# A change to a kernel

A Trainium2 kernel in raw Bass. Each change is traced through the code before it is run; then its result is given, and at the end why.

## The inputs

From the reference program:

~~~python
kernel_name = 'mk_gnn_resnorm_d2_gnn_r8_f70c3b'
~~~

The reference program's inputs, by name, type and shape:

~~~text
x: float32 [1250, 512]
src: int32 [21250]
dst: int32 [21250]
node_vec1: float32 [1250, 1]
L0_gnn_W1: float32 [512, 1024]
L0_gnn_b1: float32 [1024]
L0_gnn_W2: float32 [1024, 512]
L0_gnn_b2: float32 [512]
L0_gnn_eps: float32 [1]
L1_gnn_f_w1: float32 [64, 16]
L1_gnn_f_b1: float32 [16]
L1_gnn_f_w2: float32 [16, 16]
L1_gnn_f_b2: float32 [16]
L1_gnn_s1_w: float32 [4, 16, 512]
L1_gnn_s1_b: float32 [4, 512]
L1_gnn_b1_w: float32 [4, 16, 512]
L1_gnn_b1_b: float32 [4, 512]
L1_gnn_wq: float32 [4, 512, 512]
L1_gnn_bq: float32 [4, 512]
L1_gnn_wk: float32 [4, 512, 512]
L1_gnn_bk: float32 [4, 512]
L1_gnn_wv: float32 [4, 512, 512]
L1_gnn_bv: float32 [4, 512]
L1_gnn_wo: float32 [4, 512, 512]
L1_gnn_bo: float32 [4, 512]
L1_gnn_s2_w: float32 [4, 16, 512]
L1_gnn_s2_b: float32 [4, 512]
L1_gnn_b2_w: float32 [4, 16, 512]
L1_gnn_b2_b: float32 [4, 512]
L1_gnn_m_w1: float32 [4, 512, 512]
L1_gnn_m_b1: float32 [4, 512]
L1_gnn_m_w2: float32 [4, 512, 512]
L1_gnn_m_b2: float32 [4, 512]
~~~

## The kernel

This version passes the check below. Parts that the changes do not touch are left out, as marked.

~~~python
from contextlib import ExitStack
import numpy as np
import concourse.bass as bass
from concourse import mybir
ALU = mybir.AluOpType
ACT = mybir.ActivationFunctionType
AX = mybir.AxisListType
F32 = mybir.dt.float32
F32R = mybir.dt.float32r
BF16 = mybir.dt.bfloat16
F16 = mybir.dt.float16
I32 = mybir.dt.int32
P = 128
N = 1250
D = 512
# ... lines 16 to 19 left out
KD = D // P
NT = -(-N // P)
NP = NT * P
ET = 125
NE = E // ET
# ... lines 25 to 29 left out
BANK = 512
ROUND = 12582912.0
TWO_PI = (6.28125, 0.0019353071693331003, 1.0253131677018246e-11)
GROUPS = [(0, 512), (512, 512), (1024, N - 1024)]
# ... lines 34 to 56 left out
def turned_and_dense(product, dense, weights):
    jobs = []
    for i in range(NT + 1):
        mine = [(product, i, 0)] if i < NT else []
# ... lines 61 to 95 left out
    def __init__(self, jobs, before=None):
        self.jobs, self.products, self.before = jobs, [], before
        first = before.next_bank if before else 0
        self.made, self.act_out, self.dve_out, self.bank = {}, {}, {}, {}
        made, act, dve = before.end if before else (0, 0, 0)
        for kind, a, b in jobs:
# ... lines 102 to 123 left out
def gnn_kernel(nc, x_in, src, dst, noise, W1, b1, W2, b2, eps0, f_w1, f_b1, f_w2, f_b2, s1_w, s1_b,
# ... lines 125 to 159 left out
    x_first = nc.dram_tensor("x_first", (NT * P, D), F32, kind="Internal").ap()
    mask_dram = nc.dram_tensor("mask_dram", (NT, P, NP), F32, kind="Internal").ap()
    with ExitStack() as ctx:
        def sb(name, shape, dt=F32):
            return ctx.enter_context(nc.sbuf_tensor(name, shape, dt))
        def sem(name):
            return ctx.enter_context(nc.semaphore(name))
        ident_r = sb("ident", [P, P], F32R)
        ident = ident_r[:].bitcast(F32)
        freq = sb("freq", [32, 2])
        stat6 = sb("stat6", [P, NT, 6])
        mv = sb("mv", [P, NT, 2])
        rstd = sb("rstd", [P, NT])
        ve = sb("ve", [P, NT])
        half = sb("half", [P, 1])
        minus_one = sb("minus_one", [P, 1])
# ... lines 176 to 185 stand in the diff
        sb("slab", [P, sum(n for _, n in SLAB) // 4 + 8])
        offset = {}
        for name, size in SLAB:
            offset[name] = base
            base += size
# ... lines 191 to 197 stand in the diff
        v_low = at("x", 5120, "v_low", [P, NT, D], F32R)
        v_sum = at("x", 5120, "v_sum", [P, NT, D])
        yT = at("yp", 0, "yT", [P, 2, KD, NP], F32R)
        pT = at("yp", 0, "pT", [P, 2, NT + NT // 2, 2 * P], F32R)
        masks = [at("y", 0, "mask_y", [P, NP]), at("w", 0, "mask_w", [P, NP])] + [
            at("yp", 30720 + 5120 * n, f"mask_{n}", [P, NP]) for n in range(2)]
        q_parts = at("q_parts", 0, "q_parts", [P, 2, 2, 2 * P], F32R)
        w = at("w", 0, "w", [P, 2, 2, KD, D], F32R)
        w_raw = at("w", 0, "w_raw", [P, 2, 2, KD, D])
# ... lines 207 to 217 left out
        def turn_bank(half, R):
            return ps_flat[:, (3 + 2 * half) * BANK:(3 + 2 * half) * BANK + NT // 2 * P].rearrange("p (t r) -> p t r", r=P)[:, :, 0:R]
        def sums(gh, wd):
            return ps[:, 7, gh % 2 * 2 * P:gh % 2 * 2 * P + wd]
        def turned_places(gh, half):
# ... lines 223 to 230 stand in the diff
        phase = at("yp", 20480, "phase", [64, 2, N])
        xT = at("q", 0, "xT", [P, KD, N])
        x_high = at("w", 0, "x_high", [P, NT, D], F32R)
        x_low = at("x", 0, "x_low", [P, NT, D], F32R)
        mask_out = at("yp", 20480, "mask_out", [P, 2, NP])
        mask_log = at("yp", 30720, "mask_log", [P, 2, NP])
        hidden = at("kh", 0, "hidden", [P, H1 // P, N])
        w1_l0 = at("w", 20480, "w1_l0", [P, KD, H1])
        w2_l0 = at("w", 0, "w2_l0", [P, H1 // P, D])
        x1 = at("v", 0, "x1", [P, NT, D])
# ... lines 241 to 253 left out
        edge_of_i = at("yp", 24672, "edge_of_i", [NT, 2], I32)
        earlier = at("yp", 24704, "earlier", [NT, NT])
        rel = at("v", 0, "rel", [NT, 3, NE])
        emb = at("v", 0, "emb", [64, KD, N])
# ... lines 258 to 267 stand in the diff
        bounds_ready, bounds_turned = sem("bounds_ready"), sem("bounds_turned")
        dv = sem("dve_step")
        hot_ready, hot_used = sem("hot_ready"), sem("hot_used")
        gap_ready, dst_hot_ready, minus_dst_ready = sem("dst_gap_ready"), sem("dst_hot_ready"), sem("minus_dst_ready")
        counts_out = sem("counts_out")
        cond_dve, cond_act = sem("cond_dve"), sem("cond_act")
        made = sem("product_made")
        act_out, dve_out = sem("copied_by_scalar"), sem("copied_by_vector")
        stat_s, mv_ready, rstd_ready, ve_s, biased = (
            sem("stats_made"), sem("mean_var_ready"), sem("rstd_ready"), sem("ve"), sem("bias_added"))
        x_high_done, x_split, x_whole = sem("x_high"), sem("x_split"), sem("x_whole_again")
# ... lines 279 to 285 stand in the diff
        bv_in, bo_in, mb2_in = sem("bv_in"), sem("bo_in"), sem("m_b2_in")
        film_hi, film_ready = sem("film_high"), sem("film_ready")
        q_high, q_ready = sem("q_high"), sem("q_ready")
        o_high, o_ready = sem("o_high"), sem("o_ready")
        h_high, h_ready = sem("h_high"), sem("h_ready")
        scored, masked, negm_s, exp_done = sem("scored"), sem("masked"), sem("neg_max"), sem("exp_done")
        den_s, rec_ready, rec_turned, scaled = sem("denominator"), sem("reciprocal"), sem("reciprocal_turned"), sem("head_scaled")
        rec_clear = sem("reciprocals_cleared")
        rec_saved = [sem(f"reciprocal_saved_{n}") for n in range(2)]
        rep_in = [sem(f"reciprocal_spread_{n}") for n in range(4)]
        v_high, v_ready = sem("v_high"), sem("v_ready")
        x_spilled, x_back = sem("x_spilled"), [sem(f"x_back_{t}") for t in range(NT)]
        turned, p_high, p_ready, summed, head_out = sem("turned"), sem("weights_high"), sem("weights_ready"), sem("summed"), sem("head_out")
        x1_saved, x1_in, x1_late, added, y_out, out_s = sem("x1_saved"), sem("x1_in"), sem("x1_late"), sem("x1_added"), sem("y_out"), sem("out_written")
        passed = sem("passed_waits")
# ... lines 301 to 305 left out
        def all_edge_tiles(engine):
            found = []
            for j in range(0, NT, 4):
                n = min(4, NT - j)
                _, packed = nc.values_load_multi_w_load_instructions(table[0:1, j:j + n], engines=(engine,), min_val=0,
# ... lines 311 to 316 stand in the diff
            before = eng.snap(packed >> 14).with_bounds(min_val=0, max_val=NT * (NE // HOT + 1))
            return first, quads, before
        @block.sync
        def _(sp):
            for a, ind in enumerate((src, dst)):
                r = ind.rearrange("(t e) -> t e", e=ET)
                sp.dma_start(idx_rows[:, 2 * a, :], r[0:P]).then_inc(idx_in, 16)
                sp.dma_start(idx_rows[0:NE - P, 2 * a + 1, :], r[P:NE]).then_inc(idx_in, 16)
# ... lines 325 to 333 stand in the diff
            sp.dma_start(row_bias[:, 2, :], b2.rearrange("(o n) -> o n", o=1).broadcast_to([P, D])).then_inc(b2_in, 16)
            def load_col(n, b, i, s_):
                sp.dma_start(col_bias[:, n, :], b[i].rearrange("(m p) -> p m", p=P),
                             allow_slow_non_contiguous=True).then_inc(s_, 16)
            def load_row(n, b, i, s_):
# ... lines 339 to 347 stand in the diff
            load_col(0, bq, 0, bqk_in)
            load_col(1, bk, 0, bqk_in)
# ... lines 350 to 355 stand in the diff
            for n in range(2):
                sp.wait_ge(mask_saved[n], 16 * NT // 2)
            sp.dma_start(phase[0:32, 0, :], noise.rearrange("n o -> o n").broadcast_to([32, N])).then_inc(noise_in, 16)
            sp.wait_ge(padded, 2)
# ... lines 360 to 392 left out
            def spread_reciprocals(gh, i):
                wd = rows(2 * (gh // H)) + rows(2 * (gh // H) + 1)
                sp.wait_ge(rec_saved[gh % 2], (i * (GH // 2) + gh // 2 + 1) * 32)
                sp.dma_start(rep[:, gh % 4, 0:wd], rec_dram[gh % 4:gh % 4 + 1, 0:wd].broadcast_to([P, wd])).then_inc(rep_in[gh % 4], 16)
            def block_loads(c, more):
                i = c.block
                sp.wait_ge(film_ready, 2 * i + 1)
# ... lines 400 to 423 left out
                if more:
# ... lines 425 to 430 left out
                    sp.wait_ge(film_ready, 2 * i + 2)
# ... lines 432 to 460 left out
        def _(pool):
            nc.gpsimd.memset(ident[:], 0.0).then_inc(consts, 1)
            nc.gpsimd.memset(half[:], -0.5).then_inc(consts, 1)
# ... lines 464 to 466 left out
            nc.gpsimd.affine_select(out=ident_r[:], in_=ident[:], compare_op=ALU.not_equal, fill=1.0, base=0,
                                    pattern=[[-1, P]], channel_multiplier=1).then_inc(consts, 1)
            nc.gpsimd.iota(iota_n[:], [[1, NP]], base=0, channel_multiplier=0,
                           allow_small_or_imprecise_dtypes=True).then_inc(consts, 1)
            nc.gpsimd.iota(tl_i32[:], [[1, NE]], base=0, channel_multiplier=0).then_inc(consts, 1)
            nc.gpsimd.iota(edge_of_i[:], [[P, 2]], base=0, channel_multiplier=P).then_inc(consts, 1)
            nc.gpsimd.memset(earlier[:], 1.0).then_inc(consts, 1)
            pool.wait_ge(consts, CONSTS - 3)
            nc.gpsimd.affine_select(out=earlier[:], in_=earlier[:], compare_op=ALU.is_gt, fill=0.0, base=0,
                                    pattern=[[1, NT]], channel_multiplier=-1).then_inc(consts, 1)
            nc.gpsimd.memset(minus_one[:], -1.0).then_inc(consts, 1)
            nc.gpsimd.iota(freq[:, 0:1].bitcast(I32), [[0, 1]], base=1, channel_multiplier=1).then_inc(consts, 1)
            def rstd_of(t, n):
                R = rows(t)
                pool.wait_ge(mv_ready, n + 1)
                pool.sem_inc(passed)
                nc.gpsimd.tensor_scalar(ve[0:R, t:t + 1], mv[0:R, t, 1:2], EPS, None, ALU.add).then_inc(ve_s, 1)
# ... lines 484 to 500 stand in the diff
            for t in range(NT):
                xt = x[0:rows(t), t, :]
                nc.gpsimd.tensor_tensor(xt, x_low[0:rows(t), t, :].bitcast(F32), x_high[0:rows(t), t, :].bitcast(F32),
# ... lines 504 to 515 left out
            def add_bias(t, jl, c, row):
                R = rows(t)
                pool.wait_ge(dve_out, c.dve + jl.dve_out["FS", t, 0])
                nc.gpsimd.tensor_tensor(x[0:R, t, :], x[0:R, t, :], row_bias[0:R, row, :], ALU.add).then_inc(biased, 1)
# ... lines 520 to 523 left out
            def q_part(gh, i):
# ... lines 525 to 527 left out
                nc.gpsimd.tensor_tensor(q_parts[:, gh % 2, 1, 0:wd], q[:, h, g * 2 * P:g * 2 * P + wd],
                                        q_parts[:, gh % 2, 0, 0:wd].bitcast(F32), ALU.subtract).then_inc(q_ready, 1)
            def reciprocal(u, i):
# ... lines 531 to 533 left out
                pool.sem_inc(passed)
# ... lines 535 to 538 left out
            def scale_head_output(gh, i):
# ... lines 540 to 544 left out
                nc.gpsimd.tensor_tensor(outputs, outputs, rep[:, gh % 4, 0:wd], ALU.mult).then_inc(scaled, 1)
            def split_head_outputs(t, i):
                tile = slice(t * P, t * P + rows(t))
                pool.wait_ge(o_high, i * NT + t + 1)
                nc.gpsimd.tensor_tensor(kh[:, 1, :, tile], q[:, :, tile], kh[:, 0, :, tile].bitcast(F32),
                                        ALU.subtract).then_inc(o_ready, 1)
            def pool_block(c, more):
# ... lines 552 to 554 left out
                pool.sem_inc(passed)
# ... lines 556 to 608 left out
        def _(act):
# ... lines 610 to 648 left out
            for kind, a, b in l0.jobs:
# ... lines 650 to 661 left out
                c0, cn = GROUPS[b]
# ... lines 663 to 667 left out
            def q_part(gh, i, queries_out=None):
# ... lines 669 to 674 left out
                nc.scalar.copy(q_parts[:, gh % 2, 0, 0:wd], q[:, h, g * 2 * P:g * 2 * P + wd]).then_inc(q_high, 1)
# ... lines 676 to 679 left out
            def exp(u, i):
# ... lines 681 to 685 left out
                act.sem_inc(passed)
# ... lines 687 to 689 left out
            def products(jl, c, norm):
                for kind, a, b in jl.jobs:
# ... lines 692 to 706 left out
                    elif kind in ON_SCALAR:
                        act.wait_ge(made, c.made + jl.made[kind, a, b])
                        bank = ps[:, jl.bank[kind, a, b], :]
                        if kind == "T":
                            R = rows(a)
                            nc.scalar.copy(yT[:, 0, :, a * P:a * P + R],
                                           bank.rearrange("p (k r) -> p k r", r=P)[:, :, 0:R]).then_inc(act_out, 1)
                        elif kind == "K":
                            c0, cn = GROUPS[b]
# ... lines 716 to 719 left out
                        else:
                            c0, cn = GROUPS[b]
# ... lines 722 to 729 left out
                            nc.scalar.copy(kh[:, 0, a, c0:c0 + cn], relu_out[:, n % 2, 0:cn]).then_inc(h_high, 1)
            def attention(c):
                i = c.block
                for u, (g, h, k) in enumerate(UNITS):
# ... lines 734 to 742 left out
                    for half in range(2):
                        nc.scalar.copy(pT[:, 0, turned_places(gh, half), k * P:k * P + R], turn_bank(half, R)).then_inc(p_high, 1)
# ... lines 745 to 759 left out
        def _(dve):
            step = [0]
            def chain(ins):
                step[0] += 1
# ... lines 764 to 769 stand in the diff
                nc.vector.tensor_copy(idx_f[0:NE - P, 2 * a + 1, :], idx_rows[0:NE - P, 2 * a + 1, :]).then_inc(tiles_s, 1)
            dve.wait_ge(tiles_s, 4)
            for a, R in ((0, P), (1, NE - P)):
                chain(nc.vector.tensor_reduce(spans[0:R, 2 * a:2 * a + 1], idx_f[0:R, 2 + a, :], AX.X, ALU.min))
                chain(nc.vector.tensor_reduce(spans[0:R, 2 * a + 1:2 * a + 2], idx_f[0:R, 2 + a, :], AX.X, ALU.max))
                for n in (2 * a, 2 * a + 1):
                    nc.vector.tensor_copy(span[0:R, n, :], spans[0:R, n:n + 1].broadcast_to([R, NT])).then_inc(tiles_s, 1)
# ... lines 777 to 782 left out
            nc.vector.tensor_scalar(minus_dst[:], edge[:, 1, :], -1.0, None, ALU.mult).then_inc(minus_dst_ready, 1)
            chain(nc.vector.tensor_copy(tl_iota[:], tl_i32[:]))
            chain(nc.vector.tensor_copy(edge_of[:], edge_of_i[:]))
            dve.wait_ge(tiles_s, 12)
            nc.vector.tensor_scalar(rel[:, 0, :], tl[:, 1, :], edge_of[:, 0:1], None, ALU.is_ge)
            chain(nc.vector.tensor_scalar(rel[:, 1, :], tl[:, 0, :], edge_of[:, 1:2], None, ALU.is_lt))
            chain(nc.vector.tensor_tensor(rel[:, 0], rel[:, 0], rel[:, 1], ALU.mult))
            chain(nc.vector.scalar_tensor_tensor(rel[:, 2], rel[:, 0], -1024.0, tl_iota[:], ALU.mult, ALU.add))
            chain(nc.vector.scalar_tensor_tensor(rel[:, 1], tl_iota[:], 1.0, rel[:, 0], ALU.add, ALU.mult))
            first_tile, beyond, some = bounds[:, 0:1], bounds[:, 1:2], bounds[:, 2:3]
            chain(nc.vector.tensor_reduce(beyond, rel[:, 1], AX.X, ALU.max))
            chain(nc.vector.tensor_reduce(first_tile, rel[:, 2], AX.X, ALU.min))
            chain(nc.vector.tensor_scalar(some, first_tile, 0.0, 1024.0, ALU.is_lt, ALU.mult))
            chain(nc.vector.tensor_tensor(first_tile, first_tile, some, ALU.add))
            chain(nc.vector.tensor_scalar(beyond, beyond, 1.0, None, ALU.max))
            chain(nc.vector.scalar_tensor_tensor(first_tile, beyond, -1.0, first_tile, ALU.add, ALU.min))
            chain(nc.vector.tensor_tensor(beyond, beyond, first_tile, ALU.subtract))
            chain(nc.vector.tensor_scalar(beyond, beyond, 0.25, 0.375, ALU.mult, ALU.add))
            nc.vector.tensor_scalar(beyond, beyond, ROUND, ROUND, ALU.add, ALU.subtract).then_inc(bounds_ready, 1)
            dve.wait_ge(bounds_turned, 1)
            chain(nc.vector.tensor_copy(parts[:], ps[0:1, 7, 0:3 * NT].rearrange("p (a j) -> p a j", j=NT)))
            chain(nc.vector.scalar_tensor_tensor(parts[:, 0, :], parts[:, 1, :], float(QUADS_AT), parts[:, 0, :], ALU.mult, ALU.add))
# ... lines 805 to 811 stand in the diff
            def hots(j, t, n):
                for m in range(HOT):
                    dve.wait_ge(hot_used, n + m + 1)
                    src_hot = nc.vector.tensor_scalar(hot[0:ET, m, 0:NP], iota_n[0:ET],
                                                      edge[:, 0, bass.ds(t + m, 1)], None, ALU.is_equal)
                    if m < HOT - 2:
                        nc.vector.tensor_scalar(hot[0:ET, m, NP:NP + P], iota_n[0:ET, j * P:(j + 1) * P],
                                                edge[:, 1, bass.ds(t + m, 1)], None, ALU.is_equal).then_inc(hot_ready, 1)
                    else:
                        src_hot.then_inc(hot_ready, 1)
            for j, packed in enumerate(all_edge_tiles(mybir.EngineType.DVE)):
# ... lines 823 to 827 left out
            for t in range(NT):
                R = rows(t)
                nc.vector.tensor_tensor(x_low[0:R, t, :], x[0:R, t, :], x_high[0:R, t, :].bitcast(F32),
                                        ALU.subtract).then_inc(x_split, 1)
            def stats_begin(t):
                nc.vector.bn_stats(stat6[0:rows(t), t, :], x[0:rows(t), t, :]).then_inc(stat_s, 1)
            def stats_end(t, n):
                R = rows(t)
                dve.wait_ge(stat_s, n + 1)
                dve.sem_inc(passed)
# ... lines 838 to 841 left out
            def mask_tile(t):
# ... lines 843 to 847 left out
                nc.vector.tensor_scalar(mask_out[:, t % 2, :], counts[:, t, :], 0.5, NOTHING, ALU.is_lt,
                                        ALU.mult).then_inc(mask_dve, 1)
# ... lines 850 to 853 left out
            def noise_phases():
# ... lines 855 to 860 left out
                chain(nc.vector.tensor_scalar(ph, ph, step_of, None, ALU.mult))
                chain(nc.vector.tensor_scalar(kk, ph, float(1.0 / (2.0 * np.pi)), ROUND, ALU.mult, ALU.add))
                chain(nc.vector.tensor_scalar(kk, kk, ROUND, None, ALU.subtract))
                for part in TWO_PI:
                    chain(nc.vector.scalar_tensor_tensor(ph, kk, -part, ph, ALU.mult, ALU.add))
                nc.vector.tensor_scalar(emb[0:32, 0, :], ph, 3.1415925, -3.1415925, ALU.min, ALU.max).then_inc(cond_dve, 1)
                dve.wait_ge(cond_dve, 1)
                chain(nc.vector.scalar_tensor_tensor(kk, emb[0:32, 0, :], -1.0, emb[0:32, 0, :], ALU.mult, ALU.max))
                nc.vector.tensor_scalar(emb[0:32, 1, :], kk, -1.0, float(np.pi / 2), ALU.mult, ALU.add).then_inc(cond_dve, 1)
            def silu():
                dve.wait_ge(dve_out, l0.dve_out["C1", 2, 0])
                dve.sem_inc(cond_dve, 1)
                dve.wait_ge(cond_act, 3)
# ... lines 874 to 887 stand in the diff
                    continue
                if kind == "NB" and b * KD + a < NT:
                    mask_tile(b * KD + a)
                c0, cn = GROUPS[b if kind == "NB" else a]
# ... lines 892 to 894 left out
                bank = ps[:, l0.bank[kind, a, b], :]
                if kind == "NB":
                    if (a, b) == (0, 0):
                        dve.wait_ge(act_out, l0.act_out["XT", NT - 1, 0])
# ... lines 899 to 910 stand in the diff
            nc.vector.memset(v[:, NT - 1, :].bitcast(F32), 0.0).then_inc(tails_clear, 1)
            nc.vector.memset(v_low[:, NT - 1, :].bitcast(F32), 0.0).then_inc(tails_clear, 1)
            def v_low_part(t, i):
                dve.wait_ge(v_high, i * NT + t + 1)
                R = rows(t)
                nc.vector.tensor_tensor(v_low[0:R, t, :], v_sum[0:R, t, :], v[0:R, t, :].bitcast(F32),
                                        ALU.subtract).then_inc(v_ready, 1)
            def turn_reciprocals(gh, i):
                dve.wait_ge(rec_ready, i * U + 2 * gh + 2)
                dve.sem_inc(passed)
                nc.vector.transpose(rec_rows[:, gh % 4, :], rec[:, gh % 2, :]).then_inc(rec_turned, 1)
            def weights_low(u, i):
                gh, k = u // 2, u % 2
                R = rows(2 * (gh // H) + k)
                for half in range(2):
                    places = turned_places(gh, half)
                    dve.wait_ge(p_high, (i * U + u) * 2 + half + 1)
                    nc.vector.tensor_tensor(pT[:, 1, places, k * P:k * P + R], turn_bank(half, R),
                                            pT[:, 0, places, k * P:k * P + R].bitcast(F32), ALU.subtract).then_inc(p_ready, 1)
            def mask(u, i):
# ... lines 931 to 940 left out
                dve.sem_inc(passed)
# ... lines 942 to 944 left out
                nc.vector.tensor_scalar(small[0:R, u % 2, 1:2], small[0:R, u % 2, 0:1], -1.0, None,
                                        ALU.mult).then_inc(negm_s, 1)
# ... lines 947 to 951 left out
            def products(jl, c, norm):
                before = (norm + 1) * NT
                for kind, a, b in jl.jobs:
                    R = rows(a) if kind in ("Y", "N0", "T", "V", "WO", "M2") else P
                    if kind == "W":
# ... lines 957 to 959 left out
                        nc.vector.tensor_tensor(w[:, p, 1, :, :], w_raw[:, p, 1, :, :], w[:, p, 0, :, :].bitcast(F32),
                                                ALU.subtract).then_inc(w_ready, 1)
# ... lines 962 to 972 left out
                    if kind == "N0":
                        dve.wait_ge(rstd_ready, y_stats(a) + 1)
                        nc.vector.tensor_scalar(x[0:R, a, :], x[0:R, a, :], mv[0:R, a, 0:1], rstd[0:R, a:a + 1],
                                                ALU.subtract, ALU.mult).then_inc(l0_ready, 1)
                        dve.wait_ge(l0_ready, a + 1)
                        stats(a, n0_stats(a))
                        if a == NT - 1:
                            nc.vector.memset(kh[:, :, :, N:NP].bitcast(F32), 0.0).then_inc(tails_clear, 1)
                            dve.wait_ge(tails_clear, 3)
                        continue
                    if kind == "M1":
                        c0, cn = GROUPS[b]
                        n = b * KD + a
                        dve.wait_ge(h_high, c.block * 3 * KD + n + 1)
                        nc.vector.tensor_tensor(kh[:, 1, a, c0:c0 + cn], relu_out[:, n % 2, 0:cn],
                                                kh[:, 0, a, c0:c0 + cn].bitcast(F32), ALU.subtract).then_inc(h_ready, 1)
# ... lines 989 to 998 left out
                    bank = ps[:, jl.bank[kind, a, b], :]
                    mine = c.dve + jl.dve_out[kind, a, b]
                    if kind == "T":
                        turned_tile = bank.rearrange("p (k r) -> p k r", r=P)[:, :, 0:R]
                        high = yT[:, 0, :, a * P:a * P + R].bitcast(F32)
                        nc.vector.tensor_tensor(yT[:, 1, :, a * P:a * P + R], turned_tile, high,
                                                ALU.subtract).then_inc(dve_out, 1)
                    elif kind == "Q":
                        c0, cn = GROUPS[b]
# ... lines 1008 to 1011 left out
                    elif kind == "K":
                        c0, cn = GROUPS[b]
# ... lines 1014 to 1094 left out
        def _(pe):
            mm = nc.tensor.matmul
# ... lines 1097 to 1108 left out
            for a in range(2):
                nc.tensor.transpose(ps[0:NT, 2 + a, 0:P], span[:, a, :], ident[:])
                mine = nc.tensor.transpose(ps[0:NT, 2 + a, P:NE], span[0:NE - P, 2 + a, :], ident[0:NE - P, 0:NE - P])
            mine.then_inc(idx_t, 1)
# ... lines 1113 to 1115 left out
            def turn_x(t):
                R = rows(t)
                bank = bank_of(l0, ("XT", t, 0), zero_now)
                for k in range(KD):
                    mine = nc.tensor.transpose(bank[:, k * P:k * P + R], x[0:R, t, k * P:(k + 1) * P], ident[0:R, 0:R])
                mine.then_inc(made, 1)
# ... lines 1122 to 1124 left out
            for a, (value, onto) in enumerate(((0, ident), (1, ident), (1, earlier))):
                mine = mm(ps[0:1, 7, a * NT:(a + 1) * NT], bounds[:, value:value + 1], onto[0:NT, 0:NT], start=True, stop=True)
            mine.then_inc(bounds_turned, 1)
# ... lines 1128 to 1133 left out
            def count_block(j, place, quads, before):
                pe.wait_ge(counts_out, j + 1)
                def quad(q, first):
                    n = q * HOT
                    for m in range(HOT):
# ... lines 1139 to 1141 left out
                        for i in range(NT):
                            c0 = place * 3 * BANK + i * P
                            mine = mm(ps_flat[:, c0:c0 + P], hot[0:ET, m, i * P:(i + 1) * P], hot[0:ET, m, NP:NP + P],
                                      start=first and m == 0 and i % 4 == 0, stop=True, skip_group_check=True)
                        mine.then_inc(hot_used, 1)
# ... lines 1147 to 1149 left out
            pe.sem_inc(counts_out, 2)
# ... lines 1151 to 1155 left out
            def neighbour_sums(left, right):
                for kind, a, b in l0.jobs:
                    if kind == "NB":
                        c0, cn = GROUPS[b]
                        bank = bank_of(l0, (kind, a, b), zero_now)
                        for n in range(2):
                            for k in range(NT):
# ... lines 1163 to 1165 left out
                                mine = mm(bank[:, 0:cn], left[n](R, k)[:, a * P:(a + 1) * P], right(counts[0:R, k, c0:c0 + cn]),
                                          start=(n == 0 and k == 0), stop=(n == 1 and k == NT - 1))
                        mine.then_inc(made, 1)
# ... lines 1169 to 1173 left out
                               lambda part: part)
            for kind, a, b in l0.jobs:
                if kind in STEPS or kind in ("XT", "NB"):
                    continue
# ... lines 1178 to 1190 stand in the diff
                        pe.wait_ge(w1_in, 16)
                        pe.wait_ge(dve_out, l0.dve_out["NB", KD - 1, b])
                    for k in range(KD):
                        mine = mm(bank[:, 0:cn], w1_l0[:, k, a * P:(a + 1) * P], q[:, k, c0:c0 + cn],
                                  start=(k == 0), stop=(k == KD - 1))
                mine.then_inc(made, 1)
            PARTS = ((1, 0), (0, 1), (0, 0))
            def three_passes(to, left, right, first=True, final=True):
                for n, (a, b) in enumerate(PARTS):
                    mine = mm(to, left(a), right(b), start=first and n == 0, stop=final and n == 2)
                return mine
            def scores(u, i):
# ... lines 1203 to 1209 left out
                for b, (c0, cn) in enumerate(((0, 512), (512, 512), (1024, 256))):
                    mine = three_passes(ps[0:R, b, 0:cn], lambda n: q_parts[:, gh % 2, n, k * P:k * P + R],
                                        lambda n: kh[:, n, h, c0:c0 + cn])
                mine.then_inc(scored, 1)
            def weigh(gh, part, i):
# ... lines 1215 to 1224 left out
                for n, (a, b) in enumerate(((1, 0), (0, 0), (0, 1))):
                    if b == 1:
                        pe.wait_ge(p_ready, weights)
                    for t in HALVES[part]:
                        left = (v, v_low)[a][:, t, h * P:(h + 1) * P]
                        mine = mm(sums(gh, wd), left, pT[:, b, place + t, 0:wd], start=(n == 0 and t == 0),
                                  stop=(n == 2 and t == NT - 1))
                if part == 1:
                    mine.then_inc(summed, 1)
            def products(jl, c, norm):
                for kind, a, b in jl.jobs:
# ... lines 1236 to 1238 left out
                    if kind == "S0":
                        pe.wait_ge(dve_out, c.dve + jl.dve_out["V", NT - 4, 0])
                        pe.wait_ge(tails_clear, 3)
# ... lines 1242 to 1246 left out
                    bank = bank_of(jl, (kind, a, b), c)
                    if kind in ("FS", "FB"):
                        R = rows(a)
                        if a == 0 and kind == "FS":
# ... lines 1251 to 1258 stand in the diff
                            pe.wait_ge(w2_in, 16)
                        pe.wait_ge(act_out, l0.act_out["H", H1 // P - 1, min(a // 4, 2)])
                        for k in range(H1 // P):
                            mine = mm(bank[0:R, :], hidden[:, k, a * P:a * P + R], w2_l0[:, k, :], start=(k == 0),
                                      stop=(k == H1 // P - 1))
                    elif kind == "T":
                        R = rows(a)
                        pe.wait_ge(dve_out, c.dve + jl.dve_out["FB", a, 0])
                        for k in range(KD):
                            mine = nc.tensor.transpose(bank[:, k * P:k * P + R], y[0:R, a % 3, k * P:(k + 1) * P],
                                                       ident[0:R, 0:R])
                    elif kind in ("Q", "K", "M1"):
                        c0, cn = GROUPS[b]
# ... lines 1272 to 1276 left out
                        for k in range(KD):
                            mine = three_passes(bank[:, 0:cn], lambda n: w[:, p, n, k, a * P:(a + 1) * P],
                                                lambda n: yT[:, n, k, c0:c0 + cn], k == 0, k == KD - 1)
                    else:
# ... lines 1281 to 1289 left out
                        for k in range(KD):
                            mine = three_passes(bank[0:R, :], lambda n: left[:, n, k, a * P:a * P + R],
                                                lambda n: w[:, p, n, k, :], k == 0, k == KD - 1)
                    mine.then_inc(made, 1)
            def attention(c):
                i = c.block
                pe.wait_ge(dve_out, c.dve)
                for u, (g, h, k) in enumerate(UNITS):
# ... lines 1298 to 1303 left out
                    for half, tiles in enumerate(HALVES):
                        turn = turn_bank(half, R)
                        if u >= 1:
                            pe.wait_ge(p_ready, (i * U + u - 1) * 2 + half + 1)
                        for t in tiles:
                            if u:
                                mine = nc.tensor.transpose(turn[:, t - tiles[0], :].bitcast(F32R),
                                                           s_of(u)[:, t * P:(t + 1) * P].bitcast(F32R), ident_r[0:R, 0:R])
                            else:
                                mine = nc.tensor.transpose(turn[:, t - tiles[0], :], s_of(u)[:, t * P:(t + 1) * P], ident[0:R, 0:R])
                    mine.then_inc(turned, 1)
# ... lines 1315 to 1343 left out
~~~

## The check

Each version is built for the chip and then run in the instruction-level simulator with its race detector on. The run must end, and the outputs must be finite and agree with the reference within bounds. A version can fail by a data race, a semaphore race, a deadlock, NaN or inf, wrong values, a read of memory that it has not written, or a refusal by the build. The simulator fills memory that was never written with NaN and refuses most reads of bytes that still belong to an earlier tile. The race detector takes semaphore waits and drains, with what follows from them, as order. Queue order serves between TensorE's matmuls and transposes, except in the row-tile case below; on another engine it does not order a compute instruction's write after an earlier compute instruction's read, whatever the distance. It also counts as data races, when nothing orders them, two engines on one PSUM bank and 32-partition quadrant, reads included; two matmuls from different row tiles of one tiling mode into one bank and quadrant; and two Pool instructions in which different Q7 cores both read or both write the same 16 partitions, the cores being counted from each operand's start partition. A wait on an engine's compute instruction covers its earlier compute instructions. Most reads of SBUF or PSUM bytes last written under another tensor's name are refused, padding included.

## Change 1, to the kernel above

~~~diff
--- before.py
+++ after.py
@@ -176,10 +176,11 @@
         small = sb("small", [P, 2, 4])
         rec_rows = sb("rec_rows", [P, 4, 32])
         eps1 = sb("eps1", [P, 1])
+        low_rows = sb("low_rows", [P, 2])
         table = sb("table", [1, NT + 1], I32)
         col_bias = sb("col_bias", [P, 3, KD])
         l0_bias = sb("l0_bias", [P, H1 // P])
-        f_bias = sb("f_bias", [16, 2])
+        f_bias = sb("f_bias", [P, 2])
         SLAB = [("x", 20480), ("v_low", 5120), ("cond", 5024), ("q", 20480), ("kh", 40960), ("v", 20480), ("yp", 40960), ("q_parts", 4096),
                 ("w", 32768), ("y", 6144), ("film", 4096), ("film_raw", 4096), ("row_bias", 6144)]
         base = -(-nc.sbuf_base // 32) * 32
@@ -191,7 +192,7 @@
         def at(part, plus, name, shape, dt=F32):
             return nc.alloc_sbuf_tensor_at(name, shape, dt, offset=offset[part] + plus)
         x = at("x", 0, "x", [P, NT, D])
-        cond = at("cond", 0, "cond", [96, N], F32R)
+        cond = at("cond", 0, "cond", [P, N], F32R)
         q = at("q", 0, "q", [P, KD, N])
         kh = at("kh", 0, "kh", [P, 2, KD, NP], F32R)
         v = at("v", 0, "v", [P, NT, D], F32R)
@@ -223,8 +224,8 @@
             first = HALVES[half][0]
             return slice(first + half * (gh % 2) * (NT // 2), first + half * (gh % 2) * (NT // 2) + NT // 2)
         y = at("y", 0, "y", [P, 3, D])
-        film = at("film", 0, "film", [96, 2 * D], F32R)
-        film_raw = at("film_raw", 0, "film_raw_t", [96, 2 * D])
+        film = at("film", 0, "film", [P, D], F32R)
+        film_raw = at("film_raw", 0, "film_raw_t", [P, D])
         row_bias = at("row_bias", 0, "row_bias_t", [P, 3, D])
         relu_out = at("v", 0, "relu_out", [P, 2, D])
         counts = at("kh", 0, "counts", [P, NT, NP])
@@ -258,10 +259,13 @@
         edge = at("film", 0, "edge", [ET, 2, NEP])
         minus_dst = at("v", 10240, "minus_dst", [ET, NEP])
         dst_gap = at("v", 12288, "dst_gap", [ET, 2, P])
-        f_mats = at("q_parts", 0, "f_mats", [64, 32])
+        f_mats = at("q_parts", 0, "f_mats", [64, 16])
+        f_second = at("q_parts", 512, "f_second", [16, P])
+        cond_raw = at("v", 15360, "cond_raw", [P, N])
         ps = ctx.enter_context(nc.psum_tensor("ps", [P, 8, BANK], F32))
         ps_flat = ps[:].rearrange("p b c -> p (b c)")
         idx_in, x_in_s, small_in, noise_in = sem("idx_in"), sem("x_loaded"), sem("small_in"), sem("noise_in")
+        second_in, cond_clear = sem("second_in"), sem("cond_tiles_clear")
         w1_in, w2_in, b2_in = sem("w1_in"), sem("w2_in"), sem("b2_in")
         consts = sem("consts")
         idx_t, tiles_s = sem("idx_transposed"), sem("edge_tables")
@@ -279,7 +283,7 @@
         l0_twice, l0_ready = sem("x_twice"), sem("l0_normed")
         mask_ln, mask_dve, mask_ready, mask_saved = sem("mask_ln"), sem("mask_dve"), sem("mask_ready"), [sem(f"mask_saved_{n}") for n in range(2)]
         mask_in = [sem(f"mask_in_{n}") for n in range(4)]
-        padded, tails_clear = sem("padding_cleared"), sem("tails_clear")
+        padded, tails_clear, low_made = sem("padding_cleared"), sem("tails_clear"), sem("low_rows_made")
         w_in = [sem("w_in_first"), sem("w_in_second")]
         w_high, w_ready = sem("w_high"), sem("w_ready")
         bqk_in, mb1_in, film_in = sem("bq_bk_in"), sem("m_b1_in"), sem("film_in")
@@ -311,6 +315,7 @@
                                                                      max_val=2 ** 24 - 1)
                 found += packed
             return found
+        FILM_ROWS, FILM_BIAS, FILM_ONE = (0, 32, 48), (16, 18), 17
         def edge_tiles(eng, packed):
             first = eng.snap(packed & (QUADS_AT - 1)).with_bounds(min_val=0, max_val=NE - 1)
             quads = eng.snap((packed >> 8) & (BEFORE_AT // QUADS_AT - 1)).with_bounds(min_val=1, max_val=NE // HOT + 1)
@@ -325,9 +330,7 @@
             sp.dma_start(x[:, 0:NT - 1, :], x_in[0:(NT - 1) * P].rearrange("(t p) d -> p t d", p=P)).then_inc(x_in_s, 16)
             sp.dma_start(x[0:rows(NT - 1), NT - 1, :], x_in[(NT - 1) * P:N]).then_inc(x_in_s, 16)
             sp.dma_start(f_mats[0:64, 0:16], f_w1[:, :]).then_inc(small_in, 16)
-            sp.dma_start(f_mats[0:16, 16:32], f_w2[:, :]).then_inc(small_in, 16)
-            sp.dma_start(f_bias[:, 0:1], f_b1.rearrange("(p o) -> p o", o=1)).then_inc(small_in, 16)
-            sp.dma_start(f_bias[:, 1:2], f_b2.rearrange("(p o) -> p o", o=1)).then_inc(small_in, 16)
+            sp.dma_start(f_bias[0:16, 0:1], f_b1.rearrange("(p o) -> p o", o=1)).then_inc(small_in, 16)
             sp.dma_start(eps1[:], eps0.rearrange("(o n) -> o n", o=1).broadcast_to([P, 1])).then_inc(small_in, 16)
             sp.dma_start(l0_bias[:], b1.rearrange("(m p) -> p m", p=P), allow_slow_non_contiguous=True).then_inc(small_in, 16)
             sp.dma_start(w1_l0[:], W1.rearrange("(k p) n -> p k n", p=P)).then_inc(w1_in, 16)
@@ -339,9 +342,10 @@
                 sp.dma_start(row_bias[:, n, :], b[bass.ds(i, 1)].broadcast_to([P, D])).then_inc(s_, 16)
             def load_film(i, sw, sb_, bw, bb):
                 for c, (wt, bt) in enumerate(((sw, sb_), (bw, bb))):
-                    for r in range(3):
-                        sp.dma_start(film_raw[32 * r:32 * r + 16, c * D:(c + 1) * D], wt[i]).then_inc(film_in, 16)
-                        sp.dma_start(film_raw[32 * r + 16:32 * r + 17, c * D:(c + 1) * D], bt[bass.ds(i, 1)]).then_inc(film_in, 16)
+                    for r in FILM_ROWS:
+                        sp.dma_start(film_raw[64 * c + r:64 * c + r + 16, :], wt[i]).then_inc(film_in, 16)
+                    for r in FILM_BIAS:
+                        sp.dma_start(film_raw[64 * c + r:64 * c + r + 1, :], bt[bass.ds(i, 1)]).then_inc(film_in, 16)
             def load_w(kind, wt, i):
                 p = w_place(kind)
                 sp.dma_start(w_raw[:, p, 1, :, :], wt[i].rearrange("(k p) n -> p k n", p=P)).then_inc(w_in[p], 16)
@@ -350,6 +354,11 @@
             load_col(2, m_b1, 0, mb1_in)
             load_row(0, bv, 0, bv_in)
             load_row(1, bo, 0, bo_in)
+            sp.wait_ge(cond_clear, 2)
+            for c in range(2):
+                for r in FILM_ROWS:
+                    sp.dma_start(f_second[:, 64 * c + r:64 * c + r + 16], f_w2[:, :]).then_inc(second_in, 16)
+                    sp.dma_start(f_bias[64 * c + r:64 * c + r + 16, 1:2], f_b2.rearrange("(p o) -> p o", o=1)).then_inc(second_in, 16)
             for t in range(NT):
                 sp.wait_ge(mask_ready, t + 1)
                 sp.dma_start(mask_dram[t], mask_out[:, t % 2, :]).then_inc(mask_saved[t % 2], 16)
@@ -484,17 +493,26 @@
                 pool.wait_ge(ve_s, n + 1)
                 nc.gpsimd.tensor_tensor(rstd[0:R, t:t + 1], ve[0:R, t:t + 1], half[0:R, :], ALU.pow).then_inc(rstd_ready, 1)
             def split_film(n):
-                pool.wait_ge(film_in, (n + 1) * 12 * 16)
+                pool.wait_ge(film_in, (n + 1) * 2 * (len(FILM_ROWS) + len(FILM_BIAS)) * 16)
                 pool.sem_inc(passed)
-                nc.gpsimd.tensor_copy(film[:], film_raw[:]).then_inc(film_hi, 1)
+                nc.gpsimd.tensor_tensor(film[:], film_raw[:], low_rows[:, 0:1].broadcast_to([P, D]), ALU.mult).then_inc(film_hi, 1)
                 pool.wait_ge(film_hi, n + 1)
-                nc.gpsimd.tensor_tensor(film[64:96, :], film_raw[64:96, :], film[64:96, :].bitcast(F32),
-                                        ALU.subtract).then_inc(film_ready, 1)
+                nc.gpsimd.tensor_tensor(film[:], film_raw[:], film[:].bitcast(F32), ALU.subtract).then_inc(film_ready, 1)
                 pool.wait_ge(film_ready, n + 1)
             nc.gpsimd.memset(film_raw[:], 0.0).then_inc(padded, 1)
             pool.wait_ge(padded, 1)
-            nc.gpsimd.affine_select(out=film_raw[0:32, 0:D], in_=film_raw[0:32, 0:D], compare_op=ALU.not_equal, fill=1.0,
-                                    base=-17, pattern=[[0, D]], channel_multiplier=1).then_inc(padded, 1)
+            nc.gpsimd.affine_select(out=film_raw[0:32, :], in_=film_raw[0:32, :], compare_op=ALU.not_equal, fill=1.0,
+                                    base=-FILM_ONE, pattern=[[0, D]], channel_multiplier=1).then_inc(padded, 1)
+            pool.wait_ge(padded, 2)
+            for n, (rows_of, value) in enumerate((((0, P), 0.0), ((32, 64), 1.0), ((32, 48), 0.0), ((96, P), 1.0), ((96, 112), 0.0))):
+                if n:
+                    pool.wait_ge(low_made, n)
+                nc.gpsimd.memset(low_rows[rows_of[0]:rows_of[1], 0:1], value).then_inc(low_made, 1)
+            for n, row in enumerate((FILM_BIAS[1], 64 + FILM_BIAS[1])):
+                pool.wait_ge(low_made, 5 + n)
+                nc.gpsimd.affine_select(out=low_rows[:, 0:1], in_=low_rows[:, 0:1], compare_op=ALU.not_equal, fill=1.0,
+                                        base=-row, pattern=[[0, 1]], channel_multiplier=1).then_inc(low_made, 1)
+            pool.wait_ge(low_made, 7)
             pool.wait_ge(made, l0.made["NB", KD - 1, 2])
             pool.wait_ge(x_in_s, 32)
             pool.wait_ge(b2_in, 16)
@@ -764,6 +782,11 @@
                 ins.then_inc(dv, 1)
                 dve.wait_ge(dv, step[0])
             dve.wait_ge(consts, CONSTS)
+            nc.vector.memset(f_second[:], 0.0).then_inc(cond_clear, 1)
+            chain(nc.vector.memset(f_bias[:], 1.0))
+            dve.sem_inc(cond_clear, 1)
+            for (r0, r1), value in (((0, P), 0.0), ((32, 48), 1.0), ((96, 112), 1.0)):
+                chain(nc.vector.memset(low_rows[r0:r1, 1:2], value))
             dve.wait_ge(idx_in, 64)
             for a in range(2):
                 nc.vector.tensor_copy(idx_f[:, 2 * a, :], idx_rows[:, 2 * a, :]).then_inc(tiles_s, 1)
@@ -805,7 +828,7 @@
             chain(nc.vector.tensor_reduce(most[:], parts[:, 1, :], AX.X, ALU.max))
             chain(nc.vector.tensor_copy(table[:, NT:NT + 1], most[:]))
             nc.vector.scalar_tensor_tensor(table[:, 0:NT], parts[:, 2, :], float(BEFORE_AT), parts[:, 0, :], ALU.mult, ALU.add).then_inc(tiles_s, 1)
-            dve.wait_ge(small_in, 16 * 6)
+            dve.wait_ge(small_in, 16 * 4)
             chain(nc.vector.tensor_scalar(eps1[:], eps1[:], 1.0, None, ALU.add))
             dve.wait_ge(tiles_s, TILES_DONE)
             dve.sem_inc(hot_used, HOT)
@@ -874,14 +897,11 @@
                 chain(nc.vector.tensor_scalar(emb[0:16, 1, :], emb[0:16, 1, :], 1.0, None, ALU.add))
                 chain(nc.vector.reciprocal(emb[0:16, 1, :], emb[0:16, 1, :]))
                 nc.vector.tensor_tensor(emb[0:16, 2, :], emb[0:16, 0, :], emb[0:16, 1, :], ALU.mult).then_inc(cond_dve, 1)
-                chain(nc.vector.memset(emb[0:32, 3, :], 1.0))
             def condition_parts():
                 dve.wait_ge(dve_out, l0.dve_out["C2", 2, 0])
-                nc.vector.tensor_copy(cond[0:32, :], emb[0:32, 3, :]).then_inc(cond_dve, 1)
+                nc.vector.tensor_scalar(cond[:], cond_raw[:], low_rows[:, 1:2], None, ALU.mult).then_inc(cond_dve, 1)
                 dve.wait_ge(cond_dve, 5)
-                nc.vector.tensor_copy(cond[64:96, :], emb[0:32, 3, :]).then_inc(cond_dve, 1)
-                nc.vector.tensor_tensor(cond[32:64, :], emb[0:32, 3, :], cond[0:32, :].bitcast(F32),
-                                        ALU.subtract).then_inc(cond_dve, 1)
+                nc.vector.tensor_tensor(cond[:], cond_raw[:], cond[:].bitcast(F32), ALU.subtract).then_inc(cond_dve, 2)
                 dve.wait_ge(cond_dve, 7)
             for kind, a, b in l0.jobs:
                 if kind not in ON_VECTOR:
@@ -899,12 +919,13 @@
                     nc.vector.scalar_tensor_tensor(q[:, a, c0:c0 + cn], xT[:, a, c0:c0 + cn], eps1[:, 0:1],
                                                    bank[:, 0:cn], ALU.mult, ALU.add).then_inc(dve_out, 1)
                 elif kind == "C1":
-                    nc.vector.tensor_scalar(emb[0:16, 0, c0:c0 + cn], bank[0:16, 0:cn], f_bias[:, 0:1], None,
+                    nc.vector.tensor_scalar(emb[0:16, 0, c0:c0 + cn], bank[0:16, 0:cn], f_bias[0:16, 0:1], None,
                                             ALU.add).then_inc(dve_out, 1)
                     if a == 2:
                         silu()
                 else:
-                    nc.vector.tensor_scalar(emb[0:16, 3, c0:c0 + cn], bank[0:16, 0:cn], f_bias[:, 1:2], None,
+                    dve.wait_ge(second_in, 16 * 4 * len(FILM_ROWS))
+                    nc.vector.tensor_scalar(cond_raw[:, c0:c0 + cn], bank[:, 0:cn], f_bias[:, 1:2], None,
                                             ALU.add).then_inc(dve_out, 1)
                     if a == 2:
                         condition_parts()
@@ -1178,13 +1199,14 @@
                 bank = bank_of(l0, (kind, a, b), zero_now)
                 if kind == "C1":
                     pe.wait_ge(cond_act, 2)
-                    pe.wait_ge(small_in, 16 * 6)
+                    pe.wait_ge(small_in, 16 * 4)
                     c0, cn = GROUPS[a]
                     mine = mm(bank[0:16, 0:cn], f_mats[0:64, 0:16], phase[0:64, 0, c0:c0 + cn], start=True, stop=True)
                 elif kind == "C2":
                     pe.wait_ge(cond_dve, 4)
+                    pe.wait_ge(second_in, 16 * 4 * len(FILM_ROWS))
                     c0, cn = GROUPS[a]
-                    mine = mm(bank[0:16, 0:cn], f_mats[0:16, 16:32], emb[0:16, 2, c0:c0 + cn], start=True, stop=True)
+                    mine = mm(bank[:, 0:cn], f_second[:], emb[0:16, 2, c0:c0 + cn], start=True, stop=True)
                 elif kind == "H":
                     c0, cn = GROUPS[b]
                     if a == 0:
@@ -1251,8 +1273,8 @@
                             pe.wait_ge(film_ready, norm + 1)
                             if jl is qkv0:
                                 pe.wait_ge(cond_dve, 7)
-                        c0 = 0 if kind == "FS" else D
-                        mine = mm(bank[0:R, :], cond[:, a * P:a * P + R], film[:, c0:c0 + D], start=True, stop=True)
+                        half = slice(0, 64) if kind == "FS" else slice(64, P)
+                        mine = mm(bank[0:R, :], cond[half, a * P:a * P + R], film[half, :], start=True, stop=True)
                     elif kind == "Y":
                         R = rows(a)
                         if a == 0:
~~~

### Trace

1. Hunks in order.
   - New `low_rows` [P,2]; `f_bias` grows from [16,2] to [P,2].
   - `cond` becomes [P,N]; `film` and `film_raw` become [P,D].
   - `f_mats` shrinks to [64,16]; new `f_second` [16,P] at q_parts+512 and `cond_raw` [P,N] at v+15360.
   - New semaphores `second_in`, `cond_clear`, `low_made`; new row constants.
   - SP: the early `f_w2` and `f_b2` loads go and `f_b1` stays; film loads are re-laid; a block behind `cond_clear` loads `f_second` and column 1 of `f_bias`.
   - Pool: `split_film` multiplies by `low_rows` and subtracts; `low_rows` column 0 is built.
   - DVE: memsets of `f_second`, `f_bias` and `low_rows` column 1; `small_in` falls to 64; `condition_parts`, C1 and C2 change.
   - PE: C2 gives 128 rows; FS and FB contract 64 rows each.

2. Space and overlap. `cond` needs 1250*4 = 5000 bytes and its part has 5024. `film` needs 2048 of 4096. `f_second` covers bytes 512 to 1024 of q_parts, while `f_mats` ends at byte 64. `cond_raw` covers bytes 15360 to 20360 of v's 20480. `emb` planes 0 to 2 end at byte 15000, so the used planes miss it. Plane 3 would overlap, but its printed uses are removed. Other tenants named in lines 241 to 253 are left out. No printed line conflicts here.

3. Does the algebra still give FiLM? In the scale half, rows 0 to 15 hold high weight times high condition. Row 16 is bias times 1, row 17 is the constant 1, and row 18 is bias again.
   - For `film`, `low_rows` column 0 is 1 only at 48–63, 112–127, 18 and 82. There `film` ends as raw minus its rounded copy, the low part. Elsewhere it is raw minus 0, rounded on write.
   - For `cond`, column 1 is 1 at 32–47 and 96–111, the low condition part.
   - The sum is high·high + high·low + low·high plus bias high and low, plus 1 for the scale. Rows 19–31 have ones in `cond` but zeros in `film_raw`. The values are right, provided `f_bias` holds its intended contents.

4. Semaphore counts. `small_in` now has `f_mats`, `f_b1`, `eps1` and `l0_bias`: 4*16 = 64, matching `16 * 4`. `second_in` gets 2*3*2 = 12 DMAs = 192, matching `16 * 4 * len(FILM_ROWS)`. `film_in` gets 2*(3+2) = 10 per set, matching the new product. `cond_dve` stands at 4 after silu, reaches 5 after the `tensor_scalar`, then 7 through `.then_inc(cond_dve, 2)`, and PE waits for 7. The Trainium skill says compute semaphores step by 1 in its quick list, and it does not say that a builder refuses 2. That remains a small doubt about the build.

5. `low_made` chain. Pool's five memsets, after the first, each wait on the count before them (1 to 4). The two selects wait for 5 and 6, and the end waits for 7. Pool writes to the same partitions are therefore ordered. Memset starts 0, 32, 32, 96, 96 are quadrant starts. DVE writes column 1 only, so the bytes are disjoint, and each of its memsets is followed by `dve.wait_ge(dv, step[0])`. This part holds.

6. Is every writer of `f_bias` ordered? Column 1 first. DVE runs `chain(nc.vector.memset(f_bias[:], 1.0))`, waits for its completion, then executes `dve.sem_inc(cond_clear, 1)`. The `f_second` memset supplies the other increment. SP's `sp.wait_ge(cond_clear, 2)` precedes the `f_b2` loads, so those land after the fill.

7. Column 0 has a different history. SP issues `sp.dma_start(f_bias[0:16, 0:1], f_b1...)` with `small_in` near its start. Before it on SP stand the `idx_rows` loads, two `x` loads and the `f_mats` load; lines 317 to 333 are all printed or in the diff, and none is a wait. The `cond_clear` wait comes much later on SP. The memset writes `f_bias[:]`, both columns, all 128 partitions, so rows 0–15 of column 0 are written by both.

8. Could DVE's side order them? Before the memset DVE has only `dve.wait_ge(consts, CONSTS)` and the `f_second` memset. The printed increments of `consts` are Pool memsets, iotas and selects. DVE's wait on `small_in` is `dve.wait_ge(small_in, 16 * 4)`, long after the memset. Nor does the memset precede the DMA, since SP waits for nothing from DVE by then. Lines 464 to 466 of Pool are left out, but no printed wait there ties `consts` to `small_in`.

9. Consequence by schedule. If the DMA lands first, the fill replaces `f_b1` with 1.0, and C1 adds the wrong bias. If the fill lands first, values are right. Either way two writes to the same 16 words, one from a DMA and one from DVE, have no semaphore between them. In the old version only DMAs wrote `f_bias`, so the new full-tensor fill is what creates the conflict.

10. The remaining places. C2: `f_second` is [16,128] against `emb[0:16,2]`, giving 128 output rows and up to 512 columns, one bank. The bank is read by DVE with a [P,1] scalar into SBUF, which is legal. PE and DVE both wait for `second_in`. `cond_raw` is written in all three groups before `condition_parts` waits for the last C2.

11. FS and FB read partitions 0–63 and 64–127, so they are different row tiles. They would collide only in one bank. `bank_of(jl, (kind, a, b), c)` takes a bank per job; its body is left out. `half` on PE is a local slice, set before use. `film_raw` reloads wait on `film_ready`, whose producer is the last reader of `film_raw`.

12. Weighing. The deciding find is the unordered pair on `f_bias` column 0: SP's early `f_b1` DMA against DVE's fill of the whole tensor. It is met early in the run and exists on every schedule, because no printed wait orders these two writes. Wrong values would be only its consequence on some timings. The increment of 2 on a compute instruction is a lesser build doubt. The forecast is a data race.

Verdict before the run: it fails with a data race (chance of passing: 5 in 100).

### Result

The version failed with a data race.

~~~text
RaceCondition: Single-core race (core 0)
WRITE(f_bias) without proper synchronization with prior op WRITE(f_bias) that updates small_in to 32, but this WRITE only waited on small_in >= 0. The prior op is SDMA packets on HWDGE queue of SP (qSPDynamicHW) engines 0,1,2,3,4,5,6,7,8,9,10,11,12,13,14,15 (#7 on engine 0).
Prior Instruction I-119 :  SP DMACopy out=[dt.float32@f_bias_set:[[2, 16], [1, 1]]] in=[dt.float32@in_L1_gnn_f_b1_dram_set:[[1, 16], [1, 1]]] queue=qSPDynamicHW mode=Copy oob_is_err=True cce_op=AluOpType.bypass single_packet=False ant_dge_precooked=True  update:S[small_in]+=16
Current Instruction I-6209 : DVE Memset out=[dt.float32@f_bias_set:[[2, 128], [1, 2]]] mode=Const constant=1065353216  update:S[dve_step]++1
~~~

## Trying a fix

Steps 6 to 9 found this fault. I-119 is the `f_b1` load, taking `small_in` to 32 after `f_mats`. I-6209 is DVE's fill, whose [2, 128], [1, 2] pattern includes column 0. The repair must confine that fill to column 1, the only column needing ones.

~~~diff
--- before.py
+++ after.py
@@ -784,5 +784,5 @@
             dve.wait_ge(consts, CONSTS)
             nc.vector.memset(f_second[:], 0.0).then_inc(cond_clear, 1)
-            chain(nc.vector.memset(f_bias[:], 1.0))
+            chain(nc.vector.memset(f_bias[:, 1:2], 1.0))
             dve.sem_inc(cond_clear, 1)
             for (r0, r1), value in (((0, P), 0.0), ((32, 48), 1.0), ((96, 112), 1.0)):
~~~

The fill and the `f_b1` load now touch disjoint words. C1 reads only `f_bias[0:16, 0:1]`, which the DMA fills, and column 1 is still filled before `cond_clear` reaches 2. No count or space total changes. What remains is a fault the first one hid: a left-out tenant of `q_parts` or `v`, or a bank shared by the FS and FB row tiles. Passing is the likelier result. Chance of passing: 82 in 100.

The patched version passed the check.

The run confirms that filling column 1 alone removes the race and that no other fault stops this version in the check; it was not run on a chip. The hidden faults that the forecast feared in left-out lines did not appear. The patch cures the fault, adds no wait and gives up neither an overlap nor a part of the change.

## Why change 1 failed

A DMA's write and an engine's write to the same bytes need an order made by semaphore waits or drains, with what follows from them; the check states this rule. Before the change `f_bias` had only DMA writers, one per column, so they shared no bytes, and the wait for `16 * 6` on `small_in` covered both before use.

The two writes could give wrong values on a chip too. The Trainium skill's overview says engines are tied only by semaphores and that unsynced access to the same memory is a real hazard. If the fill landed last, `f_b1` would read as 1.0 (not run).

The trace in hindsight. The forecast was right. Steps 7 and 8 decided it, and they hold.

Step 11 could not show that FS and FB get different banks, because the body of `bank_of` is left out, and the step says so. The counts in step 4 hold: 64, 192, 10 per set and 7.

The pass of the patched version settles the doubt about `.then_inc(cond_dve, 2)`: the build accepts it, and the bank placement of step 11 passes the check. It settles nothing about a chip.

To carry over. When a change adds a fill over a whole tensor, compare its bytes with every other access to that tensor by a DMA or another engine, and for each pair that shares bytes find the order that semaphore waits or drains give; a wait ahead of one column's load does not order another's load issued before that wait.
